# A change to a kernel

A Trainium2 kernel in raw Bass. Each change is traced through the code before it is run; then its result is given, and at the end why.

## The inputs

From the reference program:

~~~python
kernel_name = 'mk_macaron_d2_jaxref_r8_055f7f'
~~~

The reference program's inputs, by name, type and shape:

~~~text
L0_attn_x: float32 [4, 512, 128]
L0_attn_w_qkv: float32 [128, 384]
L0_attn_w_proj: float32 [128, 128]
L0_attn_b_proj: float32 [128]
L0_ffn_g1: float32 [128]
L0_ffn_Wq: float32 [128, 128]
L0_ffn_Wdkv: float32 [128, 64]
L0_ffn_Wuk: float32 [64, 128]
L0_ffn_Wuv: float32 [64, 128]
L0_ffn_Wo: float32 [128, 128]
L0_ffn_g2: float32 [128]
L0_ffn_gate_w: float32 [128, 8]
L0_ffn_w1: float32 [8, 128, 256]
L0_ffn_w2: float32 [8, 256, 128]
L1_attn_ln1_g: float32 [4, 128]
L1_attn_ln1_b: float32 [4, 128]
L1_attn_Wq: float32 [4, 128, 256]
L1_attn_bq: float32 [4, 256]
L1_attn_Wk: float32 [4, 128, 256]
L1_attn_bk: float32 [4, 256]
L1_attn_w_g: float32 [4, 256, 1]
L1_attn_Wp: float32 [4, 256, 256]
L1_attn_bp: float32 [4, 256]
L1_attn_Wf: float32 [4, 256, 128]
L1_attn_bf: float32 [4, 128]
L1_attn_ln2_g: float32 [4, 128]
L1_attn_ln2_b: float32 [4, 128]
L1_attn_W1: float32 [4, 128, 512]
L1_attn_b1: float32 [4, 512]
L1_attn_W2: float32 [4, 512, 128]
L1_attn_b2: float32 [4, 128]
L1_ffn_Wr: float32 [8, 128]
L1_ffn_Wqkv: float32 [8, 128, 384]
L1_ffn_Wo: float32 [8, 128, 128]
~~~

## The kernel

This version passes the check below. Parts that the changes do not touch are left out, as marked.

~~~python
from contextlib import ExitStack
import numpy as np
import concourse.bass as bass
from concourse import mybir
P = 128
B = 4
N = 512
D = 128
NT = N // P
TILES = B * NT
H = 16
HD = D // H
# ... lines 13 to 20 left out
MK = 64
# ... lines 22 to 31 left out
        self.sem, self.per = sem, per
    def __call__(self, b, k):
        return b * self.per + k
class Chain:
    def __init__(self, eng, sem, per):
        self.eng, self.sem, self.per, self.n, self.b = eng, sem, per, 0, 0
# ... lines 38 to 42 left out
    def wait(self):
        self.eng.wait_ge(self.sem, self.b * self.per + self.n)
    def wait_apart(self, go):
        self.wait()
        self.eng.sem_inc(go, 1)
# ... lines 48 to 61 left out
def open_buffers(nc, ctx, k):
    def sb(name, shape, dt=F32):
        return ctx.enter_context(nc.sbuf_tensor(name, shape, dt))
# ... lines 65 to 89 left out
def setup(nc, k, a):
    with ExitStack() as ctx:
        take = Semaphores(nc, ctx)
        def sb(name, shape, dt=F32):
            return ctx.enter_context(nc.sbuf_tensor(name, shape, dt))
        def sem(name):
            return take(name)
# ... lines 97 to 161 left out
def attention(nc, k, name, causal):
    with ExitStack() as ctx:
        take = Semaphores(nc, ctx)
        def sb(n, shape, dt=F32):
            return ctx.enter_context(nc.sbuf_tensor(f"{name}_{n}", shape, dt))
        def sem(n):
            return take(f"{name}_{n}")
# ... lines 169 to 178 left out
        hT = sb("hT", [P, N])
# ... lines 180 to 188 left out
        qT_max = sb("qT_max", [P, 2, N], BF16)
        qT = sb("qT", [P, 2, 2, N], BF16)
        kT = sb("kT", [P, 2, 4, N], BF16)
# ... lines 192 to 195 left out
        probs = sb("probs", [P, 2, 4, NT * N])
        oT = sb("oT", [P, 2, N])
        rsum = sb("rsum", [P, 2, NT, 4])
        o = sb("o", [P, NT, D])
        oTn = sb("oTn", [P, N])
# ... lines 201 to 216 left out
        R = len(rounds)
        assert QUADS * R % 3 == 1
# ... lines 219 to 221 left out
        def keys(t):
            return P * (t + 1) if causal else N
        s_go, s_init, s_var, s_scale = sem("pool_go"), sem("init"), sem("var_done"), sem("scale_done")
# ... lines 225 to 244 left out
        score_ps = signal("score_ps", QUADS * R)
        probs_sb = signal("probs_sb", QUADS * R)
        av_ps = signal("av_ps", QUADS)
        av_sb = signal("av_sb", QUADS)
        turned_o = signal("turned_o", QUADS)
        sum_inv = signal("sum_inv", QUADS)
        o_sb = signal("o_sb", QUADS)
        oT_ps = signal("oT_ps", 1)
        oT_sb = signal("oT_sb", 1)
        proj_ps = signal("proj_ps", 1)
        out_sb = signal("out_sb", 2)
        def fronts(d, g):
            a, b = 2 * g, 2 * g + 1
            return [("turn_max", d, a), ("max", d, a, 0), ("max", d, a, 1), ("turn_max", d, b), ("max", d, a, 2),
                    ("max", d, a, 3), ("max_rows", d, a), ("max", d, b, 0), ("max", d, b, 1), ("max", d, b, 2), ("turn_q", d, a), ("max", d, b, 3), ("max_rows", d, b)]
        def prep(d):
            return [("h", d), ("qkv", d, 0), ("qkv", d, 1), ("split", d, 0), ("qkv", d, 2), ("split", d, 1),
                    ("qkv", d, 3), ("split", d, 2), ("split", d, 3)]
        def after(d, g):
            return [("av", d, g, kt) for kt in range(NT)] + [("o", d, g)]
        def merged(a, b):
            a, end = a[:-4], a[-4:]
            out, n = [], 0
            for i, step in enumerate(a):
                out.append(step)
                while n < len(b) and n * len(a) < (i + 1) * len(b):
                    out.append(b[n])
                    n += 1
            return out + b[n:] + end
        def beside(d, g, side, placing=[]):
            side = side[:LATE] + [("turn_q", d, 2 * g + 1)] + placing + side[LATE:]
            out = []
            for r in range(R):
                out.append(("score", d, g, r))
                take = -(-len(side) // (R - r))
                out += side[:take]
                side = side[take:]
            return out
        LATE, AHEAD = 4, 7
        quads = [beside(0, g, merged(fronts(0, g + 1), after(0, g - 1) if g else [])) for g in range(2)]
        tail = after(0, QUADS - 1) + [("turn_o", 0), ("proj", 0)]
        prologue = prep(0) + [("place", 0), ("place_last", 0), ("place_v", 0)] + fronts(0, 0) + quads[0]
        steady = (quads[1] +
                  beside(0, 2, merged(merged(fronts(0, 3), prep(1)[:AHEAD]) + prep(1)[AHEAD:] + [("place", 1)], after(0, 1))) +
                  beside(0, 3, after(0, 2)[:3] + merged(fronts(1, 0), after(0, 2)[3:]), [("place_last", 1)]) +
                  beside(1, 0, merged(fronts(1, 1), tail[:NT] + [("place_v", 1)] + tail[NT:])))
        epilogue = (quads[1] + beside(0, 2, merged(fronts(0, 3), after(0, 1))) +
                    beside(0, 3, after(0, 2)) + tail)
        phases = (("first", prologue), ("loop", steady), ("last", epilogue))
        in_x = ("h", "qkv", "turn_q", "o", "turn_o", "proj")
        assert [s for s in prologue if s[0] in in_x][-1] == ("turn_q", 0, 2)
        assert [s for s in steady if s[0] in in_x][-1] == ("turn_q", 1, 2)
        def run(eng, does):
            for phase, steps in phases:
                if phase == "loop":
                    with eng.Fori(0, B - 1) as b:
                        play(b, steps, does, prologue, 0)
                else:
                    play(0 if phase == "first" else B - 1, steps, does,
                         [] if phase == "first" else steady, 0 if phase == "first" else 1)
        def play(b, steps, does, before, shift):
            last = [(s[0], s[1] - shift) + s[2:] for s in before if s[0] in in_x][-1:]
            for s in steps:
                if s[0] in does:
                    does[s[0]](b + s[1], *s[2:], **({"x_was": (b, last[0] if last else None)}
# ... lines 310 to 330 left out
        with nc.Block() as block:
# ... lines 332 to 335 left out
            def _(pool):
                pool.memset(half2[:, :, :], -0.5).then_inc(s_init, 1)
                pool.wait_ge(s_init, 1)
                for i, tiles in enumerate((slice(0, NT), slice(NT, TILES))):
                    pool.wait_ge(s_var, i + 1)
# ... lines 341 to 347 left out
                def wait_apart(s, value):
                    pool.wait_ge(s.sem, value)
                    pool.sem_inc(s_go, 1)
# ... lines 351 to 355 left out
                def max_rows_step(b, p):
# ... lines 357 to 362 left out
                    pool.tensor_tensor(nm_rest[:, hs, :], negmax[:, hs, :], nm_hi[:, hs, :],
                                       ALU.subtract).then_inc(max_part.sem, 1)
# ... lines 365 to 368 left out
                    pool.tensor_tensor(rows(2), nm_rest[:, hs, :], nm_mid[:, hs, :], ALU.subtract)
# ... lines 370 to 372 left out
            def _(act):
# ... lines 374 to 380 left out
                def turn_max_step(b, p):
# ... lines 382 to 385 left out
                    if not (isinstance(b, int) and b == 0 and g < 2):
                        act.wait_ge(score_ps.sem, score_ps(b, R * (g - 1)))
# ... lines 388 to 391 left out
                def score_step(b, g, r):
                    n = R * g + r
# ... lines 394 to 400 left out
                    else:
                        dst = probs[:, g % 2, j, at[kt]:at[kt] + N]
# ... lines 403 to 415 left out
            def _(dve):
                def variances(i, tiles):
# ... lines 418 to 426 left out
                    dve.tensor_scalar(var[:, 0, own], mv[:, own, 1], eps, None, ALU.add)
                    dve.tensor_scalar(var[:, 1, own], mv[:, own, 1], 1.0 + 1e-6 if causal else 1.0,
                                      1e-6 * eps if causal else eps, ALU.mult, ALU.add).then_inc(s_var, 1)
# ... lines 430 to 433 left out
                def h_step(b):
                    first = isinstance(b, int) and b == 0
                    dve.wait_ge(s_scale, 1 if first else 2)
                    for t in range(NT):
                        tok = k.x[:, b * NT + t, :]
                        if causal:
                            dve.tensor_scalar(k.y[:, b * NT + t, :], tok, mv[:, b * NT + t, 0:1],
                                              scale[:, 0, bass.ds(b * NT + t, 1)], ALU.subtract, ALU.mult)
                        ins = dve.tensor_scalar(h[:, t, :], tok, mv[:, b * NT + t, 0:1],
                                                scale[:, 1, bass.ds(b * NT + t, 1)], ALU.subtract, ALU.mult)
# ... lines 444 to 446 left out
                def split_step(b, t):
# ... lines 448 to 451 left out
                    dve.tensor_tensor(rest[:, t, :, :], qk32[:, t, :, :], hi[:, t, :, :],
                                      ALU.subtract).then_inc(split.sem, 1)
# ... lines 454 to 456 left out
                    dve.tensor_tensor(lo[:, t, :, :], rest[:, t, :, :], mid[:, t, :, :],
                                      ALU.subtract).then_inc(split.sem, 1)
# ... lines 459 to 479 left out
                def turn_q_step(b, p):
                    dve.wait_ge(turned_q.sem, turned_q(b, p + 1))
                    if not (isinstance(b, int) and b == 0 and p < 4):
                        dve.wait_ge(score_ps.sem, score_ps(b, R * (p // 2 - 1)))
                    dve.tensor_copy(qT[:, (p // 2) % 2, p % 2, :], XQ[:, :]).then_inc(q_sb.sem, 1)
                def o_step(b, g):
                    dve.wait_ge(turned_o.sem, turned_o(b, g + 1))
                    Xo = X[:, :].rearrange("p (t j e) -> p t j e", t=NT, j=4)
                    dve.reciprocal(rsum[:, g % 2, :, :], Xo[:, :, :, HD]).then_inc(sum_inv.sem, 1)
# ... lines 489 to 493 left out
                def proj_step(b):
# ... lines 495 to 497 left out
                    dve.tensor_tensor(tok, X[:, :].rearrange("p (t d) -> p t d", t=NT), tok,
                                      ALU.add).then_inc(out_sb.sem, 1)
                    dve.wait_ge(out_sb.sem, out_sb(b, 1))
                    if causal:
                        dve.sem_inc(out_sb.sem, 1)
                    else:
                        dve.tensor_tensor(tok, k.b_att[:, :].unsqueeze(1).to_broadcast([P, NT, D]), tok,
                                          ALU.add).then_inc(out_sb.sem, 1)
# ... lines 506 to 508 left out
            def _(pe):
# ... lines 510 to 552 left out
                def score_step(b, g, r):
                    n = R * g + r
# ... lines 555 to 560 left out
                    for j, kt, col in rounds[r]:
                        w = N - q_from(kt)
                        out = S2[n % 3]
                        ins = pe.matmul(out[:, col:col + w], kT[:, g % 2, j, P * kt:P * kt + P],
                                        qT[:, g % 2, j // 2, q_from(kt):N], start=True, stop=not causal)
# ... lines 566 to 569 left out
                def av_step(b, g, kt):
                    if kt == 0:
                        pe.wait_ge(probs_sb.sem, probs_sb(b, R * (g + 1)))
# ... lines 573 to 576 left out
                    for j in range(4):
                        w = N - q_from(kt)
                        ins = pe.matmul(AV[32 * j:32 * j + 32, q_from(kt):N], v_ones[:, kt, 4 * g + j, :],
# ... lines 580 to 605 left out
def experts(nc, k, a, name):
    with ExitStack() as ctx:
        take = Semaphores(nc, ctx)
        def sb(n, shape, dt=F32):
            return ctx.enter_context(nc.sbuf_tensor(f"{name}_{n}", shape, dt))
        def sem(n):
            return take(f"{name}_{n}")
# ... lines 613 to 622 left out
        hT = sb("hT", [P, N])
# ... lines 624 to 632 left out
        hidden = sb("hidden", [P, 2, CH, N])
        bank = k.bank
        T, G = bank[0], bank[1]
        s_weighed, s_go = sem("weighed"), sem("go")
# ... lines 637 to 647 left out
        with nc.Block() as block:
# ... lines 649 to 652 left out
            def _(pool):
                pool.memset(drop[:, :, :], FAR).then_inc(s_init, 1)
                pool.memset(logits[:, :, :], FAR).then_inc(s_init, 1)
                for n, own in enumerate((slice(0, NT), slice(NT, TILES))):
                    pool.wait_ge(s_sq0 if n == 0 else s_sq, 1)
                    pool.tensor_scalar(rms[:, own], ms[:, own], 1.0 / D, 1e-6, ALU.mult, ALU.add).then_inc(s_ms, 1)
# ... lines 659 to 687 left out
            def _(dve):
                own = Chain(dve, sem("dve_step"), 9)
                weighed = Chain(dve, s_weighed, EXPERTS)
                for t in range(NT):
                    ins = dve.tensor_tensor_reduce(squares[:, t, :], k.y[:, t, :], k.y[:, t, :], 1.0, 0.0,
                                                   ALU.mult, ALU.add, ms[:, t:t + 1])
# ... lines 694 to 702 left out
                def batch(b, more):
# ... lines 704 to 708 left out
                    own.wait_apart(s_go)
# ... lines 710 to 714 left out
                    dve.tensor_tensor(away[:, :, :], logits[:, :, 0:EXPERTS],
                                      best[:, :, 0:1].to_broadcast([P, NT, EXPERTS]), ALU.subtract).then_inc(away_sb.sem, 1)
                    own.wait_apart(s_go)
# ... lines 718 to 727 left out
                    own(dve.tensor_reduce(total[:, :], gates[:, :, :], AX.X, ALU.add))
                    own.wait()
                    own(dve.reciprocal(total[:, :], total[:, :]))
# ... lines 731 to 736 left out
                    for e in range(EXPERTS):
# ... lines 738 to 741 left out
                        for t in range(NT):
                            tok = k.y[:, b * NT + t, :]
                            ins = dve.scalar_tensor_tensor(out=tok, in0=O[:, P * t:P * t + P], scalar=gates[:, t, e:e + 1],
                                                           in1=tok, op0=ALU.mult, op1=ALU.add)
                        weighed(ins)
                    weighed.wait()
                    for t in range(NT):
                        tok = k.x[:, b * NT + t, :]
                        dve.scalar_tensor_tensor(out=tok, in0=k.y[:, b * NT + t, :], scalar=0.5, in1=tok,
                                                 op0=ALU.mult, op1=ALU.add)
# ... lines 752 to 798 left out
def rope_table():
# ... lines 800 to 802 left out
    ang = (np.arange(N, dtype=np.float32)[:, None] * inv).astype(np.float32)
    c, s = np.cos(ang).astype(np.float32), np.sin(ang).astype(np.float32)
    return np.ascontiguousarray(np.concatenate([c, c, s, s], axis=1))
def mosa(nc, k, name, make_rot):
    with ExitStack() as ctx:
        take = Semaphores(nc, ctx)
        def sb(n, shape, dt=F32):
            return ctx.enter_context(nc.sbuf_tensor(f"{name}_{n}", shape, dt))
        def sem(n):
            return take(f"{name}_{n}")
        def signal(n, per):
            return Signal(sem(n), per)
        E = MEXP
        PAIRS = E // 2
        TAKEN = -1.0
        router_rows, w_qkv, w_rot, w_out, rope = k.router_rows, k.w_qkv, k.w_rot, k.w_out, k.rope
        router = sb("router", [P, 32])
        stats = sb("stats", [P, TILES, 6])
        mv = sb("mv", [P, TILES, 2])
        var = sb("var", [P, TILES])
        rstd = sb("rstd", [P, TILES])
        hT = sb("hT", [P, N])
        grow = sb("grow", [P, N])
        gate = sb("gate", [P, N])
        work = sb("work", [P, 2, N])
        best = sb("best", [P, 8])
        chosen = sb("chosen", [P, N], BF16)
        chosenT = sb("chosenT", [P, NT, P], BF16)
        upto = sb("upto", [P, NT, N], BF16)
        rank = sb("rank", [P, N], BF16)
        rankT = sb("rankT", [P, NT, P])
        gate_part = sb("gate_part", [P, 3, N], BF16)
        gate_rest = sb("gate_rest", [P, 2, N])
        select = sb("select", [P, B * PAIRS, P], BF16)
        count = sb("count", [P, E, MK])
        slot = sb("slot", [P, 1])
        order_mask = sb("order_mask", [P, MK])
        onehot = sb("onehot", [P, NT, E * MK])
        h = sb("h", [P, NT, D])
        xg = sb("xg", [P, E * MK])
        turn = sb("turn", [P, E * MK])
        rot_a = sb("rot_a", [ROT, 2, E * MK])
        rot_b = sb("rot_b", [ROT, 2, E * MK])
        qr = sb("qr", [P, E * MK])
        kr = sb("kr", [P, E * MK])
        v = sb("v", [P, PAIRS, D])
        scores = sb("scores", [P, PAIRS, MK])
        top = sb("top", [P, PAIRS])
        total = sb("total", [P, PAIRS])
        probs = sb("probs", [P, PAIRS, MK])
        diag = sb("diag", [P, PAIRS, P])
        diagT = sb("diagT", [P, PAIRS, P])
        avT = sb("avT", [P, PAIRS, P])
        pre = sb("pre", [P, PAIRS, D])
        gate_sb = sb("gate_sb", [P, PAIRS, N])
        scatter = sb("scatter", [P, PAIRS, N])
        bank = k.bank
        s_made, s_made2, s_stat, s_var, s_rstd = (sem(n) for n in ("made", "made2", "stat", "var_done", "rstd_done"))
        s_rps, s_rsb = sem("router_ps"), sem("router_sb")
        s_h, s_hps, s_hsb, s_logit = sem("h_ready"), sem("hT_ps"), sem("hT_sb"), sem("logit_ps")
        s_grow, s_chosen, s_cps, s_csb, s_rank, s_rkm, s_rtps, s_ranked = (sem(n) for n in (
            "grown", "chosen_done", "chosenT_ps", "chosenT_sb", "rank_ps", "rank_done", "rankT_ps", "ranked"))
        copied = signal("h_copied", 1)
        hot = signal("onehot_done", 1)
        xg_ps, xg_sb = signal("xg_ps", 1), signal("xg_sb", 1)
        tab_ps, tab_sb = signal("turn_ps", 1), signal("turn_sb", 1)
        proj_ps = signal("qk_ps", 2)
        v_ps, v_sb = signal("v_ps", 1), signal("v_sb", 1)
        rest_sb = signal("unturned_sb", 2)
        qk_sb = signal("qk_sb", 1)
        sc_ps = signal("score_ps", 1)
        away_sb = signal("away_sb", 1)
        exp_sb = signal("exp_sb", 1)
        diag_sb = signal("diag_sb", 1)
        dT_ps, dT_sb = signal("diagT_ps", 1), signal("diagT_sb", 1)
        av_ps, av_sb = signal("av_ps", 1), signal("av_sb", 1)
        pre_ps, pre_sb = signal("pre_ps", 1), signal("pre_sb", 1)
        bc_ps, g_sb, sc_sb = signal("broadcast_ps", PAIRS), signal("gate_sb_done", PAIRS), signal("scatter_sb", PAIRS)
        out_ps = signal("out_ps", 1)
        with nc.Block() as block:
            @block.sync
            def _(sp):
                sp.nop()
            @block.gpsimd
            def _(pool):
                for b in range(B):
                    own = slice(NT * b, NT * b + NT)
                    pool.wait_ge(s_var, b + 1)
                    pool.tensor_tensor(rstd[:, own], var[:, own], k.half[:, own], ALU.pow).then_inc(s_rstd, 1)
                pool.memset(upto[:, :, :], 1.0).then_inc(s_made, 1)
                pool.memset(select[:, :, :], 0.0).then_inc(s_made, 1)
                pool.memset(order_mask[:, :], 0.0).then_inc(s_made, 1)
                pool.memset(diag[:, :, :], 0.0).then_inc(s_made, 1)
                pool.iota(count[:, :, :], pattern=[[0, E], [1, MK]], base=1, channel_multiplier=0,
                          allow_small_or_imprecise_dtypes=True).then_inc(s_made, 1)
                pool.iota(slot[:, :], pattern=[[0, 1]], base=1, channel_multiplier=1,
                          allow_small_or_imprecise_dtypes=True).then_inc(s_made, 1)
                pool.wait_ge(s_made, 6)
                pool.affine_select(out=upto[:, :, :], in_=upto[:, :, :], compare_op=ALU.is_ge, fill=0.0, base=0,
                                   pattern=[[-P, NT], [1, N]], channel_multiplier=-1).then_inc(s_made2, 1)
                for e2 in range(2):
                    for b in range(B):
                        ins = pool.affine_select(out=select[:, PAIRS * b:PAIRS * b + PAIRS, MK * e2:MK * e2 + MK],
                                                 in_=select[:, PAIRS * b:PAIRS * b + PAIRS, MK * e2:MK * e2 + MK],
                                                 compare_op=ALU.not_equal, fill=1.0, base=-32 * b - e2,
                                                 pattern=[[-2, PAIRS], [0, MK]], channel_multiplier=1)
                        ins.then_inc(s_made2, 1)
                pool.affine_select(out=order_mask[:, :], in_=order_mask[:, :],
                                   compare_op=ALU.is_ge, fill=NEG, base=0, pattern=[[-1, MK]],
                                   channel_multiplier=1).then_inc(s_made2, 1)
                if make_rot:
                    pool.wait_ge(k.mosa_in, 64)
                    for i in range(2):
                        pool.tensor_scalar(w_rot[:, :, i, 0:ROT // 2], w_qkv[:, :, D * i + ROT // 2:D * i + ROT], -1.0, None,
                                           ALU.mult).then_inc(k.rot_made, 1)
                        pool.tensor_copy(w_rot[:, :, i, ROT // 2:ROT], w_qkv[:, :, D * i:D * i + ROT // 2]
                                         ).then_inc(k.rot_made, 1)
            @block.scalar
            def _(act):
                for b in range(B):
                    act.wait_ge(s_hps, b + 1)
                    if b > 0:
                        act.wait_ge(s_logit, b)
                    act.copy(hT[:, :], bank[b % 2][:, :]).then_inc(s_hsb, 1)
                act.wait_ge(s_logit, B)
                act.activation(grow[:, :], bank[2][:, :], ACT.Exp, scale=-1.0).then_inc(s_grow, 1)
                def copy_h(b):
                    act.copy(h[:, :, :], k.y[:, bass.ds(b * NT, NT), :]).then_inc(copied.sem, 1)
                def chosen_tokens(b):
                    act.wait_ge(xg_ps.sem, xg_ps(b, 1))
                    act.copy(xg[:, :], bank[0][:, :]).then_inc(xg_sb.sem, 1)
                def chosen_turns(b):
                    act.wait_ge(tab_ps.sem, tab_ps(b, 1))
                    act.copy(turn[:, :], bank[1][:, :]).then_inc(tab_sb.sem, 1)
                def gate_copy(b, i):
                    act.wait_ge(bc_ps.sem, bc_ps(b, i + 1))
                    act.copy(gate_sb[:, i, :], bank[2 + i % 2][:, :]).then_inc(g_sb.sem, 1)
                def batch(b, more):
                    if more:
                        copy_h(b + 1)
                    for i, dst in enumerate((qr, kr)):
# ... lines 944 to 969 left out
            @block.vector
            def _(dve):
                first = Chain(dve, sem("dve_first"), 0)
                own = Chain(dve, sem("dve_step"), 6)
                dve.memset(router[:, :], 0.0)
                def variances(b):
                    for t in range(NT * b, NT * b + NT):
                        ins = dve.bn_stats(stats[:, t, :], k.x[:, t, :])
                    first(ins)
                    first.wait()
                    for t in range(NT * b, NT * b + NT):
                        ins = dve.bn_aggr(mv[:, t, :], stats[:, t, :])
                    first(ins)
                    first.wait()
                    own = slice(NT * b, NT * b + NT)
                    dve.tensor_scalar(var[:, own], mv[:, own, 1], 1e-5, None, ALU.add).then_inc(s_var, 1)
                variances(0)
                dve.wait_ge(s_rps, 1)
                dve.tensor_copy(router[:, 0:E], bank[3][:, 0:E]).then_inc(s_rsb, 1)
                for b in range(B):
                    if b + 1 < B:
                        variances(b + 1)
                    dve.wait_ge(s_rstd, b + 1)
                    for t in range(NT * b, NT * b + NT):
                        ins = dve.tensor_scalar(k.y[:, t, :], k.x[:, t, :], mv[:, t, 0:1], rstd[:, t:t + 1],
                                                ALU.subtract, ALU.mult)
                    ins.then_inc(s_h, 1)
                dve.wait_ge(s_grow, 1)
                first(dve.tensor_scalar(grow[:, :], grow[:, :], 1.0, None, ALU.add))
                first.wait()
                first(dve.reciprocal(gate[:, :], grow[:, :]))
                first.wait()
                for r in range(MK // 8):
                    src = gate[:, :] if r == 0 else work[:, (r - 1) % 2, :]
                    first(dve.max(best[:, :], src))
                    first.wait()
                    first(dve.match_replace(out=work[:, r % 2, :], in_to_replace=best[:, :], in_values=src,
                                            imm_value=TAKEN))
                    first.wait()
                dve.tensor_scalar(chosen[:, :], work[:, (MK // 8 - 1) % 2, :], TAKEN, None,
                                  ALU.is_equal).then_inc(s_chosen, 1)
                first(dve.tensor_copy(gate_part[:, 0, :], gate[:, :]))
                first.wait()
                first(dve.tensor_tensor(gate_rest[:, 0, :], gate[:, :], gate_part[:, 0, :], ALU.subtract))
                first.wait()
                first(dve.tensor_copy(gate_part[:, 1, :], gate_rest[:, 0, :]))
                first.wait()
                first(dve.tensor_tensor(gate_part[:, 2, :], gate_rest[:, 0, :], gate_part[:, 1, :], ALU.subtract))
                dve.wait_ge(s_cps, 1)
                dve.tensor_copy(chosenT[:, :, :].rearrange("p t r -> p (t r)"),
                                bank[0][:, 0:256].bitcast(BF16)).then_inc(s_csb, 1)
                dve.wait_ge(s_rank, 1)
                dve.wait_ge(s_chosen, 1)
                dve.tensor_tensor(rank[:, :], bank[1][:, :], chosen[:, :], ALU.mult).then_inc(s_rkm, 1)
                dve.wait_ge(s_rtps, 1)
                dve.tensor_copy(rankT[:, :, :].rearrange("p t r -> p (t r)"),
                                bank[0][:, 0:256].bitcast(BF16)).then_inc(s_ranked, 1)
                dve.wait_ge(s_ranked, 1)
                dve.wait_ge(s_made2, 10)
                first(dve.tensor_scalar(slot[MK:P, :], slot[MK:P, :], float(-MK), None, ALU.add))
                first(dve.tensor_copy(order_mask[MK:P, :], order_mask[0:MK, :]))
                first.wait()
                def make_onehot(b):
                    for c in range(NT):
                        ins = dve.tensor_tensor(onehot[:, c, :].rearrange("p (e j) -> p e j", e=E),
                                                rankT[:, c, bass.ds(b * 32, E)].unsqueeze(2).to_broadcast([P, E, MK]),
                                                count[:, :, :], ALU.is_equal)
                    ins.then_inc(hot.sem, 1)
                def make_scatter(b, i):
                    dve.wait_ge(g_sb.sem, g_sb(b, i + 1))
                    dve.scalar_tensor_tensor(out=scatter[:, i, :], in0=bank[4 + i % 2][:, :], scalar=slot[:, 0:1],
                                             in1=gate_sb[:, i, :], op0=ALU.is_equal, op1=ALU.mult).then_inc(sc_sb.sem, 1)
                def batch(b, more):
                    own.start(b)
                    dve.wait_ge(tab_sb.sem, tab_sb(b, 1))
                    if more:
                        make_onehot(b + 1)
                    for i, (src, dst) in enumerate(((bank[2], qr), (bank[3], kr))):
                        dve.wait_ge(rest_sb.sem, rest_sb(b, i + 1))
                        dve.tensor_tensor(rot_a[:, i, :], src[0:ROT, :], turn[0:ROT, :], ALU.mult)
                        own(dve.tensor_tensor(rot_b[:, i, :], bank[4 + i][ROT:P, :], turn[ROT:P, :], ALU.mult))
                        own.wait()
                        ins = dve.tensor_tensor(dst[0:ROT, :], rot_a[:, i, :], rot_b[:, i, :], ALU.add)
                    ins.then_inc(qk_sb.sem, 1)
                    dve.wait_ge(sc_ps.sem, sc_ps(b, 1))
                    own(dve.scalar_tensor_tensor(out=scores[:, :, :],
                                                 in0=bank[7][:, 0:PAIRS * MK].rearrange("p (a m) -> p a m", a=PAIRS),
                                                 scalar=D ** -0.5,
                                                 in1=order_mask[:, :].unsqueeze(1).to_broadcast([P, PAIRS, MK]),
                                                 op0=ALU.mult, op1=ALU.add))
                    own.wait()
                    own(dve.tensor_reduce(top[:, :], scores[:, :, :], AX.X, ALU.max))
                    own.wait()
                    dve.tensor_tensor(scores[:, :, :], scores[:, :, :], top[:, :].unsqueeze(2).to_broadcast([P, PAIRS, MK]),
                                      ALU.subtract).then_inc(away_sb.sem, 1)
                    make_scatter(b, 0)
                    dve.wait_ge(exp_sb.sem, exp_sb(b, 1))
                    own(dve.tensor_reduce(total[:, :], probs[:, :, :], AX.X, ALU.add))
                    own.wait()
                    own(dve.reciprocal(total[:, :], total[:, :]))
                    own.wait()
                    for e2 in range(2):
                        rows = slice(MK * e2, MK * e2 + MK)
                        ins = dve.tensor_tensor(diag[rows, :, MK * e2:MK * e2 + MK], probs[rows, :, :],
                                                total[rows, :].unsqueeze(2).to_broadcast([MK, PAIRS, MK]), ALU.mult)
# ... lines 1075 to 1078 left out
                    for t in range(NT):
                        tok = k.x[:, b * NT + t, :]
                        dve.scalar_tensor_tensor(out=tok, in0=bank[7][:, P * t:P * t + P], scalar=0.5, in1=tok,
                                                 op0=ALU.mult, op1=ALU.add)
# ... lines 1083 to 1087 left out
            @block.tensor
            def _(pe):
                pe.wait_ge(k.mosa_in, 64)
                pe.transpose(bank[3][:, 0:E], router_rows[:, :], k.ident[0:E, 0:E]).then_inc(s_rps, 1)
                for b in range(B):
                    pe.wait_ge(s_h, b + 1)
                    if b >= 2:
                        pe.wait_ge(s_hsb, b - 1)
                    for t in range(NT):
                        ins = pe.transpose(bank[b % 2][:, P * t:P * t + P], k.y[:, NT * b + t, :], k.ident[:, :])
                    ins.then_inc(s_hps, 1)
                    if b == 0:
                        pe.wait_ge(s_rsb, 1)
                    pe.wait_ge(s_hsb, b + 1)
                    pe.matmul(bank[2][32 * b:32 * b + 32, :], router[:, :], hT[:, :], start=True,
                              stop=True).then_inc(s_logit, 1)
                pe.wait_ge(s_chosen, 1)
                for c in range(NT):
                    ins = pe.transpose(bank[0][:, 64 * c:64 * c + 64].bitcast(BF16), chosen[:, P * c:P * c + P], k.identb[:, :])
                ins.then_inc(s_cps, 1)
                pe.wait_ge(s_csb, 1)
                pe.wait_ge(s_made2, 10)
                for c in range(NT):
                    ins = pe.matmul(bank[1][:, :], chosenT[:, c, :], upto[:, c, :], start=c == 0, stop=c == NT - 1)
                ins.then_inc(s_rank, 1)
                pe.wait_ge(s_rkm, 1)
                for c in range(NT):
                    ins = pe.transpose(bank[0][:, 64 * c:64 * c + 64].bitcast(BF16), rank[:, P * c:P * c + P], k.identb[:, :])
                ins.then_inc(s_rtps, 1)
                pe.wait_ge(k.rot_made, 4)
                def gather_tokens(b, chunks):
                    if 0 in chunks:
                        pe.wait_ge(copied.sem, copied(b, 1))
                        pe.wait_ge(hot.sem, hot(b, 1))
                    for c in chunks:
                        ins = pe.matmul(bank[0][:, :], h[:, c, :], onehot[:, c, :], start=c == 0, stop=c == NT - 1)
                    if c == NT - 1:
                        ins.then_inc(xg_ps.sem, 1)
                def gather_turns(b, chunks):
                    for c in chunks:
                        ins = pe.matmul(bank[1][:, :], rope[:, c, :], onehot[:, c, :], start=c == 0, stop=c == NT - 1)
                    if c == NT - 1:
                        ins.then_inc(tab_ps.sem, 1)
                def spread(b, i):
                    if i >= 2:
                        pe.wait_ge(sc_sb.sem, sc_sb(b, i - 1))
                    sel = select[:, b * PAIRS + i, :]
                    pe.matmul(bank[4 + i % 2][:, :], sel, rank[:, :], start=True, stop=True)
                    for part in range(3):
                        ins = pe.matmul(bank[2 + i % 2][:, :], sel, gate_part[:, part, :], start=part == 0, stop=part == 2)
                    ins.then_inc(bc_ps.sem, 1)
                def batch(b, more):
                    pe.wait_ge(xg_sb.sem, xg_sb(b, 1))
                    for i in range(2):
                        for e in range(E):
                            cols = slice(MK * e, MK * e + MK)
                            pe.matmul(bank[2 + i][:, cols], w_qkv[:, e, D * i:D * i + D], xg[:, cols], start=True, stop=True)
                            ins = pe.matmul(bank[4 + i][ROT:P, cols], w_rot[:, e, i, :], xg[:, cols], start=True, stop=True)
                        ins.then_inc(proj_ps.sem, 1)
                    for e in range(E):
                        half = slice(MK * (e % 2), MK * (e % 2) + MK)
                        ins = pe.matmul(bank[6][half, D * (e // 2):D * (e // 2) + D], xg[:, MK * e:MK * e + MK],
# ... lines 1150 to 1154 left out
                    for e in range(E):
                        half = slice(MK * (e % 2), MK * (e % 2) + MK)
                        cols = slice(MK * e, MK * e + MK)
                        ins = pe.matmul(bank[7][half, MK * (e // 2):MK * (e // 2) + MK], qr[:, cols], kr[:, cols],
# ... lines 1159 to 1180 left out
                    for e in range(E):
                        half = slice(MK * (e % 2), MK * (e % 2) + MK)
                        ins = pe.matmul(bank[3][half, D * (e // 2):D * (e // 2) + D],
                                        avT[:, e // 2, MK * (e % 2):MK * (e % 2) + MK], w_out[:, e, :],
# ... lines 1185 to 1200 left out
def additive(nc, k, a, name="add"):
    with ExitStack() as ctx:
        take = Semaphores(nc, ctx)
        def sb(n, shape, dt=F32):
            return ctx.enter_context(nc.sbuf_tensor(f"{name}_{n}", shape, dt))
        def sem(n):
            return take(f"{name}_{n}")
# ... lines 1208 to 1255 left out
        hT1 = sb("hT1", [P, B, N])
        hT2 = sb("hT2", [P, N])
# ... lines 1258 to 1274 left out
        hidden = sb("hidden", [P, CH, N])
# ... lines 1276 to 1280 left out
        s_made, s_first, s_go, s_go_sp = sem("made"), sem("first"), sem("go"), sem("go_sp")
# ... lines 1282 to 1332 left out
        with nc.Block() as block:
            @block.sync
            def _(sp):
# ... lines 1336 to 1374 left out
                with sp.Fori(0, DEPTH - 1) as i:
                    sp.wait_ge(t_sb.sem, t_sb(i, BEFORE))
                    sp.sem_inc(s_go_sp, 1)
                    sp.wait_ge(in_use.sem, in_use(i, 1))
                    sp.sem_inc(s_go_sp, 1)
                    sp.wait_ge(bias_ok.sem, bias_ok(i, 1))
                    sp.sem_inc(s_go_sp, 1)
                    sp.wait_ge(bpf_made.sem, bpf_made(i, 1))
                    sp.sem_inc(s_go_sp, 1)
# ... lines 1384 to 1387 left out
                    sp.sem_inc(s_go_sp, 1)
                    sp.wait_ge(w2_in_use.sem, w2_in_use(i, 1))
                    sp.sem_inc(s_go_sp, 1)
# ... lines 1391 to 1393 left out
            def _(pool):
                pool.memset(ones[:, :], 1.0).then_inc(s_made, 1)
                pool.memset(half2[:, :, :], -0.5).then_inc(s_made, 1)
                pool.memset(three[:, :], 1.0).then_inc(s_made, 1)
                pool.memset(row_is[:, :], 0.0).then_inc(s_made, 1)
                pool.wait_ge(s_made, 4)
                pool.affine_select(out=three[:, :], in_=three[:, :], compare_op=ALU.is_ge, fill=0.0, base=2,
                                   pattern=[[0, P]], channel_multiplier=-1).then_inc(s_made, 1)
                pool.affine_select(out=row_is[:, :], in_=row_is[:, :], compare_op=ALU.not_equal, fill=1.0, base=0,
                                   pattern=[[-1, 3]], channel_multiplier=1).then_inc(s_made, 1)
                for n, (_, b) in enumerate(normals):
                    pool.wait_ge(s_first, n + 1)
                    pool.tensor_tensor(rstd[:, 0, tiles(b)], var[:, 0, tiles(b)], half2[:, 0, tiles(b)],
                                       ALU.pow).then_inc(s_made, 1)
                def make_bpf(i, at):
                    pool.wait_ge(t_sb.sem, at)
                    pool.wait_ge(s_rows.sem, s_rows(i, 48))
                    pool.tensor_tensor(bpf_rows[:, :], fold_rows[:, W:W + D], bf_rows[:, :],
                                       ALU.add).then_inc(bpf_made.sem, 1)
# ... lines 1413 to 1416 left out
                def add_rows(b, rows, done):
                    tok = z[:, tiles(b), :]
                    pool.tensor_tensor(tok, tok, rows[:, :].unsqueeze(1).to_broadcast([P, NT, D]),
                                       ALU.add).then_inc(done.sem, 1)
# ... lines 1421 to 1558 left out
            def _(dve):
# ... lines 1560 to 1562 left out
                def normal_stats(step, j, src, which, eps, done):
# ... lines 1564 to 1566 left out
                    step.wait_apart(s_go)
# ... lines 1568 to 1572 left out
                    dve.tensor_scalar(var[:, j, span], mv[:, j, span, 1], eps, None, ALU.add).then_inc(done, 1)
                def normal(j, src, dst, which, shift=0):
                    for t in which:
                        ins = dve.tensor_scalar(dst[:, t - shift, :], src[:, t, :], mv[:, j, t, 0:1],
                                                rstd[:, j, t:t + 1], ALU.subtract, ALU.mult)
                    return ins
                def statistics(kind, b):
# ... lines 1580 to 1582 left out
                    else:
                        dve.wait_ge(s_made, MADE + normals.index(("x", b)) + 1)
                        first(normal(0, k.x, z, own))
                        first.wait_apart(s_go)
                        normal_stats(first, 0, z, own, 1e-6, s_first)
                for n, (kind, b) in enumerate(normals):
                    statistics(kind, b)
                    if n > 0 and normals[n - 1][0] == "z":
                        b = normals[n - 1][1]
                        dve.wait_ge(s_made, MADE + n)
                        normal(0, z, zn1, range(NT * b, NT * b + NT)).then_inc(zn1_ok.sem, 1)
                dve.wait_ge(s_made, MADE + len(normals))
                normal(0, z, zn1, range(NT * (B - 1), TILES)).then_inc(zn1_ok.sem, 1)
                split = Chain(dve, sem("split_step"), 6)
                def bias_parts(i):
# ... lines 1598 to 1602 left out
                    split(dve.tensor_tensor(b_rest[:, :], rows, b_hi[:, :], ALU.subtract))
# ... lines 1604 to 1606 left out
                    split(dve.tensor_tensor(b_lo[:, :], b_rest[:, :], b_mid[:, :], ALU.subtract))
                    split(dve.tensor_scalar(b_sum[:, :], b_hi[:, :], row_is[:, 0:1], None, ALU.mult))
                    split.wait()
                    split(dve.scalar_tensor_tensor(out=b_rest[:, :], in0=b_mid[:, :], scalar=row_is[:, 1:2],
                                                   in1=b_sum[:, :], op0=ALU.mult, op1=ALU.add))
                    split.wait()
                    dve.scalar_tensor_tensor(out=b_parts[:, :], in0=b_lo[:, :], scalar=row_is[:, 2:3],
                                             in1=b_rest[:, :], op0=ALU.mult, op1=ALU.add).then_inc(bias_ok.sem, 1)
                    split.end()
                def tile_out(i, b, t, at=None):
# ... lines 1617 to 1623 left out
                    dve.tensor_tensor(qf[:, n, :], F[:, 0:W], fold_rows[:, 0:W], ALU.add).then_inc(f_sb.sem, 1)
                def norms(own, i, b):
# ... lines 1626 to 1629 left out
                    dve.sem_inc(s_go, 1)
# ... lines 1631 to 1636 left out
                    own(dve.tensor_tensor(ss[:, 1, ts], ss[:, 1, ts], kmv[:, ts, 1], ALU.add))
                    own.wait()
                    own(dve.tensor_scalar(ss[:, 1, ts], ss[:, 1, ts], float(ADIM), None, ALU.mult))
# ... lines 1640 to 1650 left out
                def summed(i, b):
                    one = slice(b, b + 1)
                    dve.wait_ge(sums_ps.sem, sums_ps(i, b + 1))
                    own(dve.tensor_reduce(over[:, :, one], S[:, 0:2 * NT].rearrange("p (s t) -> p s t", s=2).unsqueeze(2),
                                          AX.X, ALU.add))
# ... lines 1656 to 1659 left out
                    own(dve.scalar_tensor_tensor(out=coef[:, one], in0=over[:, 1, one], scalar=ln[:, 1:2], in1=u[:, one],
                                                 op0=ALU.mult, op1=ALU.add))
# ... lines 1662 to 1666 left out
                def global_vector(i, b):
# ... lines 1668 to 1670 left out
                    for c in range(C2):
                        ins = dve.scalar_tensor_tensor(out=G[:, c, one], in0=coef[:, one], scalar=bqkp[:, 0, c:c + 1],
                                                       in1=S[:, c:c + 1], op0=ALU.mult, op1=ALU.add)
# ... lines 1674 to 1679 left out
                def add_q(i, b):
                    dve.wait_ge(bpf_ok.sem, bpf_ok(i, b + 1))
                    for t in range(NT * b, NT * b + NT):
                        ins = dve.scalar_tensor_tensor(out=z[:, t, :], in0=qf[:, t, 0:D], scalar=inv[:, 0, t:t + 1],
                                                       in1=z[:, t, :], op0=ALU.mult, op1=ALU.add)
                    own(ins)
                def add_k(i, b):
                    dve.wait_ge(inv_ok.sem, inv_ok(i, 2 * b + 2))
                    dve.wait_ge(kp_ps.sem, kp_ps(i, b + 1))
                    dve.tensor_tensor(kp4[:, :, :], S[:, :].rearrange("p (t d) -> p t d", t=NT),
                                      M_bk[:, 1, :].unsqueeze(1).to_broadcast([P, NT, D]), ALU.add
# ... lines 1691 to 1693 left out
                    for t in range(NT):
                        tok = z[:, NT * b + t, :]
                        ins = dve.scalar_tensor_tensor(out=tok, in0=kp4[:, t, :], scalar=inv[:, 1, NT * b + t:NT * b + t + 1],
                                                       in1=tok, op0=ALU.mult, op1=ALU.add)
                    own(ins)
                    own.wait_apart(s_go)
                    normal_stats(own, 1, z, range(NT * b, NT * b + NT), 1e-6, var_ok[1].sem)
                def ln1_stats(i, b):
                    dve.wait_ge(out_read.sem, out_read(i, b + 1))
                    dve.sem_inc(s_go, 1)
# ... lines 1704 to 1714 left out
                def end_mlp(i, m):
# ... lines 1716 to 1718 left out
                    dve.tensor_tensor(tok, OUT[:, :].rearrange("p (t d) -> p t d", t=NT), tok,
                                      ALU.add).then_inc(out_read.sem, 1)
                def layer(i, first, more):
# ... lines 1722 to 1757 left out
                    else:
                        end_mlp(i, B - 1)
                        dve.wait_ge(out_read.sem, out_read(i, B))
                        dve.tensor_tensor(k.x[:, :, :], k.x[:, :, :], z[:, :, :], ALU.add)
                run(dve, layer, before)
            @block.tensor
            def _(pe):
# ... lines 1765 to 1938 left out
                pe.wait_ge(s_made, 6)
# ... lines 1940 to 1966 left out
def kernel(**inputs):
# ... lines 1968 to 1975 left out
    out = nc.dram_tensor("out_0", (B, N, D), F32, kind="ExternalOutput").ap()
# ... lines 1977 to 1979 left out
~~~

## The check

Each version is built for the chip and then run in the instruction-level simulator with its race detector on. The run must end, and the outputs must be finite and agree with the reference within bounds. A version can fail by a data race, a semaphore race, a deadlock, NaN or inf, wrong values, a read of memory that it has not written, or a refusal by the build. The simulator fills memory that was never written with NaN and refuses most reads of bytes that still belong to an earlier tile.

## Change 1, to the kernel above

~~~diff
--- before.py
+++ after.py
@@ -276,7 +276,7 @@
             out = []
             for r in range(R):
                 out.append(("score", d, g, r))
-                take = -(-len(side) // (R - r))
+                take = len(side) // (R - r)
                 out += side[:take]
                 side = side[take:]
             return out
~~~

### Trace

1. One hunk, inside `beside(d, g, side, placing)`. It alters `take = -(-len(side) // (R - r))` (ceiling) to `take = len(side) // (R - r)` (floor). No buffer, shape or semaphore total is named. What moves is where the side steps (`turn_max`, `max`, `av`, `turn_q`, `o`, `prep`) fall among the `("score", d, g, r)` steps. The same lists drive PE, ACT, DVE and Pool through `play`.

2. Are all side steps still issued? At r = R-1 the divisor is 1, so `take = len(side)` and the list empties. No step is dropped, and side steps keep their relative order. Final semaphore totals are therefore unchanged. That question closes on the divisor reaching 1.

3. What is R? `assert QUADS * R % 3 == 1`, with four quads (fronts and quads run 0..3), needs R % 3 == 1. One score block is `w = N - q_from(kt)` columns, for 4 heads times NT = 4 key tiles. Full attention gives 16 blocks of 512 columns; with `out = S2[n % 3]` one bank wide, R = 16, and 64 % 3 = 1. Causal gives 4*(512+384+256+128) = 5120 columns, or 10 banks; 40 % 3 = 1. The lines that build `rounds` are left out, but both figures satisfy the assert.

4. Which side step feeds scores of the same quad? `side = side[:LATE] + [("turn_q", d, 2 * g + 1)] + placing + side[LATE:]` with LATE = 4 puts turn_q of the second pair at index 4. The score matmul reads `qT[:, g % 2, j // 2, ...]`, so heads j = 2, 3 read what `turn_q` for p = 2g+1 copies by `dve.tensor_copy(qT[:, (p // 2) % 2, p % 2, :], XQ[:, :]).then_inc(q_sb.sem, 1)`. With heads taken in order, the first such round is r = 8 for R = 16 and about r = 5 for R = 10.

5. First quad: `beside(0, 0, fronts(0, 1))` has 13 + 1 = 14 side steps. R = 16, floor: takes 0, 0, then 14//14 = 1 from r = 2, so index 4 follows score 6, still before score 8. R = 10, floor: 14//10 = 1, 13//9 = 1, 12//8 = 1, 11//7 = 1, 10//6 = 1, so index 4 follows score 4, before score 5. This quad keeps its order under that head order.

6. Middle quad: `beside(0, 1, ...)` has 13 + 5 + 1 = 19 steps. R = 16: takes 1 each at r = 0..4, index 4 after score 4. R = 10: 19//10 = 1, 18//9 = 2, 16//8 = 2, index 4 after score 2. Nothing is late here.

7. Last quad in the epilogue: `beside(0, 3, after(0, 2))`. `after` has four av steps and one o, so side has 6 steps: av, av, av, av, turn_q(0, 7), o. Old ceiling: one step from r = 0, turn_q after score 4. New floor, R = 16: 6//16 = 0 until 16 - r = 6, so index 0 follows score 10, and turn_q follows score 14. R = 10: index 0 follows score 4, and turn_q follows score 8. In both cases turn_q comes after rounds that need its pair.

8. Does anything else produce pair 7's qT earlier? `fronts(d, g)` holds only `("turn_q", d, a)` with a = 2g, the first pair. Pair 7 comes only from this late step. Its DVE copy begins with `dve.wait_ge(turned_q.sem, turned_q(b, p + 1))`, and the turning is done on PE at its own turn_q step. PE's matmuls run in program order, so the turn cannot overtake an earlier score.

9. What would the PE score step do? Its waits (lines 555 to 560) are left out. The signal `q_sb` is incremented by the copy and has to guard that read. A wait for pair 7 stands on PE ahead of the transpose that lets DVE raise `q_sb`: PE waits for DVE, DVE waits for `turned_q` from PE. Scores for heads 2 and 3 have no other source. Were no wait there, the score would read old qT and give wrong values or a race, but the passing kernel needs that cross-engine wait.

10. Other movements: later av steps wait for `probs_sb` of the previous quad, already finished. The ACT `turn_max` wait on `score_ps(b, R * (g - 1))` names an earlier quad. Neither adds a cycle.

11. Ranking: the epilogue cycle in quad 3 is certain on every schedule, given a q_sb wait before heads 2 and 3. The forecast is a deadlock, with PE stopped in the last batch's last quad.

Verdict before the run: it deadlocks (chance of passing: 4 in 100).

### Result

The version deadlocked.

~~~text
DeadlockException: Deadlock detected!
simulate(): machine quiescent with 13 timeline(s) still parked — deadlock:
  Core 0: PE waits for DVE, DVE waits for PE.
  The program has branches, so an instruction said to be still to come may never run.
  Core 0: PE is stuck at I-3175 (EventSemaphore, just before kernel.py:564): mla1_q_sb (Sem126) is 31 and must be >= 32. DVE I-1727 (TensorCopy, kernel.py:484) would add 1, but comes 1 instruction after I-1726, where DVE is stuck.
  Core 0: DVE is stuck at I-1726 (EventSemaphore, just before kernel.py:484): mla1_turned_q (Sem125) is 31 and must be >= 32. PE I-3208 (Mat
~~~

## Trying a fix

Steps 7 to 9 found it: pair 7's turn_q is the 32nd, so PE at `mla1_q_sb` 31 and DVE at `mla1_turned_q` 31 wait on each other. The repair tried here bounds how late index `LATE` falls, through `take`.

~~~diff
--- before.py
+++ after.py
@@ -277,5 +277,5 @@
             for r in range(R):
                 out.append(("score", d, g, r))
-                take = len(side) // (R - r)
+                take = max(len(side) // (R - r), int(r <= LATE))
                 out += side[:take]
                 side = side[take:]
~~~

Rounds 0 to 4 now each issue at least one side step, so index 4, the late turn_q, follows score 4 at the latest, as in the passing kernel. Afterwards the floor still holds steps back. In the last quad the o step follows the final score; its relative order and all totals stay. The remaining risk is a hidden wait or race around that late o step or a later place_last, since their bodies are left out. Chance of passing: 88 in 100.

The patched version passed the check.

The run confirms that the deadlock is gone; the patched version was not run on a chip. The patch cures the fault and keeps the floor from round 5 on, giving up its delay before that where the floor would take no step. Another way, not run, is to insert the late `turn_q` in `beside` at a fixed round that comes before the first score which needs it.

## Why change 1 failed

The rule, from the code and the message, is that an engine cannot pass its own wait to reach the instruction that would release it. Before the change the ceiling took at least one side step per round while any were left, so even the shortest list issued its late turn soon enough. A chip would hang too, as the Trainium skill's page "Debugging Trainium Hangs" names unsatisfiable semaphore waits as a cause; not run there.

The trace in hindsight. Step 7 decided it, and its counts hold, as do the 14 and 19 side steps of steps 5 and 6. Step 4's head order and step 9's PE wait rested on left-out lines; the message settles the wait and places it ahead of the PE instruction that likely raises `mla1_turned_q`. The patched version, which moves only the side steps, passed and so bears out step 7. R for `mla1` and the exact round remain unprinted.

To carry over. When a change alters how producer steps are spread among consumer steps on one in-order engine, recount the shortest list as well: find the slot where each producer lands and compare it with the first step that waits for its result.
